# A change to a kernel

A Trainium2 kernel in raw Bass. Each change is traced through the code before it is run; then its result is given, and at the end why.

## The inputs

From the reference program:

~~~python
kernel_name = 'mk_adj_preln_d4_adj_r2_2b8be6'
~~~

The reference program's inputs, by name, type and shape:

~~~text
x: float32 [4096, 128]
adj: float32 [4096, 4096]
L0_gnn_gat_W: float32 [3, 128, 128]
L0_gnn_gat_a: float32 [3, 256, 1]
L0_gnn_edge_Wih: float32 [384, 128]
L0_gnn_edge_Whh: float32 [384, 128]
L0_gnn_edge_bih: float32 [384]
L0_gnn_edge_bhh: float32 [384]
L0_gnn_node_Wih: float32 [384, 128]
L0_gnn_node_Whh: float32 [384, 128]
L0_gnn_node_bih: float32 [384]
L0_gnn_node_bhh: float32 [384]
L1_gnn_weight: float32 [128, 128]
L1_gnn_bias: float32 [128]
L2_gnn_W: float32 [128, 128]
L2_gnn_attn_src: float32 [1, 128]
L2_gnn_attn_dst: float32 [1, 128]
L3_gnn_evals: float32 [4096]
L3_gnn_t: float32 [1]
~~~

## The kernel

This version passes the check below. Parts that the changes do not touch are left out, as marked.

~~~python
from contextlib import ExitStack, nullcontext
import concourse.bass as bass
from concourse import mybir
F32 = mybir.dt.float32
BF16 = mybir.dt.bfloat16
I32 = mybir.dt.int32
ALU = mybir.AluOpType
ACT = mybir.ActivationFunctionType
AX = mybir.AxisListType
P = 128
N = 4096
C = 128
T = N // P
CH = 512
Q = N // CH
B = CH // P
G = T // B
SLOT = B * CH
# ... lines 19 to 24 stand in the diff
STEEP = 2.0 ** 126
NEAR_UNIT = 2.0 ** -64
TINY = 1e-15
MAXNORM = 1.0 - 1e-5
# ... lines 29 to 31 left out
NEG0 = 32
VC = 1 + 3 * 2 * HEADS
class Chain:
    def __init__(self, engine, sem):
        self.engine, self.sem, self.at, self.n = engine, sem, 0, 0
    def __call__(self, instruction):
        self.n += 1
        instruction.then_inc(self.sem, 1)
        self.engine.wait_ge(self.sem, self.at + self.n)
    def also(self, instruction):
        self.n += 1
        instruction.then_inc(self.sem, 1)
    def enter(self, i, per):
        self.kept, self.per = self.at + self.n, per
        self.at, self.n = i * per + self.kept, 0
    def leave(self, times):
        assert self.n == self.per, (self.n, self.per)
        self.at, self.n = self.kept + times * self.per, 0
class Count:
    def __init__(self):
        self.at, self.n = 0, 0
# ... lines 53 to 55 left out
    def enter(self, i, per):
        self.kept, self.per = self.at + self.n, per
        self.at, self.n = i * per + self.kept, 0
    def leave(self, times):
        assert self.n == self.per, (self.n, self.per)
        self.at, self.n = self.kept + times * self.per, 0
def s_flat(s, i):
# ... lines 63 to 70 stand in the diff
            return ctx.enter_context(nc.sbuf_tensor(name, shape, dt))
        def sem(name):
            return ctx.enter_context(nc.semaphore(name))
        banks = [ctx.enter_context(nc.psum_tensor(f"bank{i}", [P, CH], F32)) for i in range(8)]
        arena = sb("arena", [P, 189 * 256])
        def at(kb, *dims, dt=F32):
            n = 1
            for d in dims:
                n *= d
            words = n if dt == F32 else n // 2
            start = int(kb * 256)
            v = arena[:, start:start + words]
            if dt != F32:
                v = v.bitcast(dt)
            if len(dims) == 1:
                return v
            names = "abcd"[:len(dims)]
            return v.rearrange(f"p ({' '.join(names)}) -> p {' '.join(names)}", **dict(zip(names, dims)))
        ring = [at(8 * s, SLOT) for s in range(G)]
        ring_all = at(0, G * SLOT)
        groups = [r.rearrange("p (b i) -> p b i", b=B) for r in ring]
        X = at(64, T, C)
        R = 80
        H = at(R, T, C)
        HT = at(R + 16, N)
        mask_pos = [at(R + 32 + 4 * i, B, CH, dt=BF16) for i in range(2)]
        mask_neg = [at(R + 40 + 4 * i, B, CH, dt=BF16) for i in range(2)]
        ep, dd = at(R + 32, N)[0:4, :], at(R + 50, N)[0:HEADS, :]
        em = at(R + 70, CH)
        slope_p, slope_m = [at(R + 66, CH), at(R + 98, CH)], [at(R + 68, CH), at(R + 100, CH)]
        sums = at(R + 72, N)
        gwT = at(R + 88, HEADS * C)
        V, VR = at(R + 90, T, 2 * HEADS), at(R + 91, T, 2 * HEADS)
        V19 = at(R + 92, T, VC, dt=BF16)
        gw = at(R + 104, HEADS * C)
        NM, DEN = at(R + 105.5, 2, T * HEADS), at(R + 106.25, 2, T * HEADS)
        sup_c = at(R + 107, CH)
        rows = at(R + 80, P)[0:HEADS * T, :]
        e_bc = at(R + 32, 2 * HEADS, HALF)
        no_edge, not_positive_edge = (at(R + 80 + 4 * i, HALF, dt=BF16) for i in range(2))
# ... lines 111 to 121 stand in the diff
        junk = at(R + 86, B, C)
        M1 = at(R + 32, T, C)
        TMP = at(R + 48, T, C)
        ACC = at(R + 64, T, C)
        chunk = at(R + 80, CH)
        src_bc = at(R + 16, N)
        M2 = at(R, T, C)
        acc4, tmp4, h4 = (at(R + 48 + 2 * i, B, C) for i in range(3))
        hT4 = at(R + 54, CH)
        not_positive = [at(R + 82 + 4 * i, HALF, dt=BF16) for i in range(2)]
        masked_src = at(R + 90, HALF)
        dst_all = [at(R + 48, N), at(R + 32, N)]
# ... lines 134 to 137 left out
        not_i = sb("not_i", [P, 15 * P], BF16)
# ... lines 139 to 147 left out
        w2s = sb("w2s", [P, C])
        avec = sb("avec", [P, 4, C])
# ... lines 150 to 152 left out
        ecol = sb("ecol", [P, T, 8])
        flag = sb("flag", [NEG0 + 1, 1])
        flag_i = sb("flag_i", [NEG0 + 1, 1], I32)
        nmx = sb("nmx", [P, G * HEADS])
        nmf = sb("nmf", [P, 3, HEADS * T])
        s = sb("s", [P, 19, T])
        s4 = sb("s4", [P, 13, B])
        bn, mv = sb("bn", [P, B, 6]), sb("mv", [P, B, 2])
# ... lines 161 to 167 stand in the diff
        gat_d = nc.dram_tensor("gat_d", (3 * T, P), F32, kind="Internal").ap()
        names = """const_loaded edges_sloped src_second_broadcast hw_turned hw_turn_copied sums_copied
            support_group_ready first_dst_loaded first_loaded second_broadcast x_added gru_scaled ln_factors
            squares_ready dve_chain signed_chain plain_chain edges_scaled blocks_cleared edge_cols_copied
# ... lines 172 to 195 stand in the diff
        def settle(engine, name):
            engine.sem_inc(S[name], 1)
        block = ctx.enter_context(nc.Block())
        @block.sync
        def _(sp):
            def load(p, i, g, src):
                sp.wait_ge(freed[g], i + (used[p] + 1))
                dst = ring[g] if p == PASS_GATMAX else groups[g]
                sp.dma_start(dst, src).then_inc(loaded[g], 16)
            for k in range(4):
                sp.dma_start(X[:, G * k:G * k + G, :], x_v[:, G * k:G * k + G, :]).then_inc(x_loaded[k], 16)
            for dst, src in ((ident[:], ident_in), (gwT, gatWT), (ga[:], gata), (not_i[:], notI_in)):
# ... lines 208 to 214 stand in the diff
                        with sp.Fori(0, 4) as i:
                            for g in range(G):
                                n = used[p] + half * 8 + g // 4 + 1
                                for slot, dst, src in (
                                        (g % 4, ring[g % 4], natural[:, bass.ds(i * G + g, 1), half * HALF:(half + 1) * HALF]
                                         .rearrange("p r j -> p (r j)")),
# ... lines 221 to 226 stand in the diff
                            for g in range(G):
                                load(p, i + 4 * half, g,
                                     natural[:, bass.ds(i * G + g, 1), half * HALF:(half + 1) * HALF]
                                     .rearrange("p r j -> p (r j)"))
                else:
                    v = streams[p].rearrange("(t p) i -> p t i", p=P)
                    with sp.Fori(0, Q) as q:
                        for g in range(G):
                            load(p, q, g, v[:, B * g:B * g + B, bass.ds(q * CH, CH)])
        @block.gpsimd
        def _(pool):
            pool.memset(ones[:], 1.0).then_inc(S["ones_ready"], 1)
            for name, n in (("logits_used", 3), ("probs_free", 4)):
# ... lines 240 to 250 left out
            pool.dma_start(hT_d, HT).then_inc(S["hT_stored"], 16)
            pool.wait_ge(S["edges_scaled"], 2)
            pool.dma_start(e_d[0:HEADS, :], ep[0:HEADS, :]).then_inc(S["edges_stored"], 16)
# ... lines 254 to 260 stand in the diff
                                   e_d[first_row + h, half * HALF:(half + 1) * HALF].partition_broadcast(P))\
                        .then_inc(S[signal], 16)
            broadcast(0, 0, 0, "e_broadcast")
            with pool.If(any_negative):
# ... lines 265 to 267 left out
            for half in range(2):
                if half:
                    with pool.If(any_negative):
# ... lines 271 to 273 left out
                for part in (2 * half, 2 * half + 1):
                    with pool.Fori(0, 2) as i:
                        for g in range(G):
                            n = 16 * (used[PASS_MAX] + 4 * part + g // 4 + 1)
                            if part in (0, 3):
                                pool.wait_ge(loaded[g % 4], i * 32 + n)
                                settle(pool, "pool_settled")
                                d = ring_all[:, bass.ds(i * (G * P) + (g % 4 * SLOT + g * P), P)]
                                pool.tensor_tensor(d, d, not_i[:, 7 * P:8 * P], ALU.mult).then_inc(S["blocks_cleared"], 1)
                            pool.wait_ge(loaded[4 + g % 4], i * 32 + n)
                            settle(pool, "pool_settled")
                            d = diagonal_blocks(4 + g % 4)
                            m = not_i[:, bass.ds(i * P + (2 * part + 7 - g) * P, P)].unsqueeze(1).broadcast_to([P, B, P])
                            pool.tensor_tensor(d, d, m, ALU.mult).then_inc(S["support_group_ready"], 1)
                            if g == 4:
                                with pool.If(i) if part == 0 else nullcontext():
                                    pool.wait_ge(S["support_copied"], i + (2 * part + 1))
                                    settle(pool, "pool_settled")
                                    pool.dma_start(sup_d[:, bass.ds(i * CH + 2 * part * CH, CH)], sup_c)\
                                        .then_inc(S["support_stored"], 16)
            pool.wait_ge(S["support_copied"], Q + 1)
            pool.dma_start(sup_d[:, Q * CH:], sup_c).then_inc(S["support_stored"], 16)
            pool.wait_ge(S["nm_rows_ready"], 1)
            pool.dma_start(nm_d, rows[:]).then_inc(S["nm_stored"], 16)
# ... lines 298 to 347 stand in the diff
                pool.tensor_tensor(x4, x4, scaled4, ALU.add).then_inc(S["x_added"], 1)
            pool.wait_ge(S["gat_rows_ready"], 1)
            pool.dma_start(gat_d[0:T, :], rows[0:T, :]).then_inc(S["gat_rows_stored"], 16)
            pool.wait_ge(S["gat_rows_stored"], 16)
            for half, signal in enumerate(("src_broadcast", "src_second_broadcast")):
                pool.dma_start(src_bc[:, half * HALF:(half + 1) * HALF],
                               gat_d[half * (T // 2):(half + 1) * (T // 2), :].rearrange("t p -> (t p)").partition_broadcast(P))\
# ... lines 355 to 359 left out
            for piece, signal in ((slice(0, CH), "first_dst_loaded"), (slice(CH, N), "dst_loaded")):
                for h in range(2):
                    pool.dma_start(dst_all[h][:, piece], dst_v[h, piece].partition_broadcast(P)).then_inc(S[signal], 16)
            def sum_weights(q, first):
                for g in range(1, G):
                    pool.wait_ge(S["gat_w_ready"], q * G + (g + 1))
                    if g > 1:
                        pool.wait_ge(S["gat_summed"], q * (G - 1) + (g - 1))
                    elif not first:
                        pool.wait_ge(S["den_summed"], q)
                    settle(pool, "pool_settled")
                    pool.tensor_tensor(w_sum, gat_p[0] if g == 1 else w_sum, gat_p[g % 4], ALU.add)\
                        .then_inc(S["gat_summed"], 1)
# ... lines 373 to 375 left out
            with pool.Fori(0, Q) as q:
                pool.wait_ge(S["ready_to_store"], q + 1)
                settle(pool, "pool_settled")
                pool.dma_start(out_v[:, bass.ds(q * B, B), :], X[:, bass.ds(q * B, B), :]).then_inc(S["out_stored"], 16)
            pool.wait_ge(S["out_stored"], 16 * Q)
        @block.tensor
        def _(pe):
# ... lines 383 to 404 left out
            def product(p, u, stationary, grows=None):
                def product_chunk(q, grows):
                    for g in range(G):
                        pe.wait_ge(loaded[g], q * 16 + 16 * (used[p] + 1))
# ... lines 409 to 413 left out
                        last.then_inc(freed[g], 1)
# ... lines 415 to 440 left out
            with pe.Fori(0, Q) as q:
                for g in range(G):
# ... lines 443 to 449 left out
                    last.then_inc(freed[g], 1)
                pe.wait_ge(S["sums_copied"], q * 2 + 2)
            def add_parts(q, i):
                part = sums[:, bass.ds(q * CH, CH)]
                pe.matmul(banks[2 * i][0:4, :], sel[:, 0:4], part, start=True, stop=True)
                pe.matmul(banks[2 * i + 1][0:3, :], sel[:, 4:7], part, start=True, stop=True).then_inc(S["edges_summed"], 1)
# ... lines 456 to 469 left out
            pe.sem_inc(S["support_copied"], 1)
            with pe.Fori(0, Q) as q:
                pe.wait_ge(S["support_copied"], q + 1)
                for g in range(G):
# ... lines 474 to 477 left out
                    last.then_inc(freed[4 + g % 4], 1)
# ... lines 479 to 481 left out
            def turn_group(k):
# ... lines 483 to 486 left out
                last.then_inc(S["hw_turned"], 1)
            turn_group(0)
            turn_group(1)
            for k in range(G):
                pe.wait_ge(S["hw_turn_copied"], k + 1)
                for t in range(B * k, B * k + B):
                    if t >= 2:
                        pe.wait_ge(S["hw_copied"], t - 1)
                    pe.matmul(banks[1 + t % 2][:, 0:HEADS * C], hT_pair[k % 2][:, (t - B * k) * P:(t - B * k + 1) * P], gw,
                              start=True, stop=True).then_inc(S["hw_ready"], 1)
# ... lines 497 to 518 stand in the diff
                    pe.wait_ge(S["gru_out"], n - 1)
# ... lines 520 to 526 stand in the diff
                pe.matmul(bank[2][:], wx[cell][:, 2 * C:], xin, start=True, stop=True)
                pe.matmul(bank[3][:], wh[cell][:, 2 * C:], HT[:, chunk_q], start=True, stop=True).then_inc(S["gates_done"], 1)
            def turn_gru(q):
                pe.wait_ge(S["gru_out"], min(2 * q + 3, 2 * Q))
                for b in range(B):
                    last = pe.transpose(banks[3][:, b * P:(b + 1) * P], so[q % 2][:, b * P:(b + 1) * P], ident[:])
# ... lines 533 to 539 stand in the diff
                    turn_gru(q - 1)
            turn_gru(Q - 1)
            for k in turn(1):
# ... lines 543 to 555 left out
            def hyperbolic(q, first):
                if not first:
                    pe.wait_ge(S["chunk_evacuated"], q)
                for g in range(G):
# ... lines 560 to 565 left out
                    pe.wait_ge(loaded[g], q * 16 + 16 * (used[PASS_HYP] + 1))
# ... lines 567 to 569 left out
                    last.then_inc(freed[g], 1)
# ... lines 571 to 581 left out
            def attend(q, first):
# ... lines 583 to 594 left out
                pe.wait_ge(S["gat_summed"], q * (G - 1) + (G - 1))
                for b in range(B):
                    last = pe.matmul(banks[3][0:1, :], ones[:], w_sum[:, b, :], start=(b == 0), stop=(b == B - 1))
                last.then_inc(S["den_summed"], 1)
# ... lines 599 to 613 left out
        def _(act):
# ... lines 615 to 621 left out
            def evacuate(q, p, u):
                act.wait_ge(freed[G - 1], q + (used[p] + 2))
                act.activation(chunk, banks[0][:], ACT.Copy).then_inc(S["chunk_evacuated"], 1)
                act.wait_ge(S["chunk_turned"], q + (8 * u + 1))
            for q in range(Q):
                root(0, q)
                if q == 0:
                    act.wait_ge(S["u_ready"], 1)
                    act.activation(U[:], banks[4][:, 0:6], ACT.Copy).then_inc(S["u_ready"], 1)
# ... lines 631 to 634 left out
            act.activation(V.rearrange("p t v -> p (t v)"), banks[5][:, 0:6 * T], ACT.Copy).then_inc(S["v_copied"], 1)
            act.wait_ge(S["sums_cleared"], 1)
            with act.Fori(0, Q) as q:
                act.wait_ge(freed[G - 1], q + 2)
                act.activation(sums[0:VC, bass.ds(q * CH, CH)], banks[3][0:VC, :], ACT.Copy).then_inc(S["sums_copied"], 1)
# ... lines 640 to 661 left out
            for part in range(4):
                with act.Fori(0, 2) as i:
                    for g in range(G):
                        if g % 2 == 0:
                            slot = (g + 1) % 4
                            act.wait_ge(loaded[slot], i * 32 + 16 * (used[PASS_MAX] + 4 * part + (g + 1) // 4 + 1))
                            if part in (0, 3):
                                act.wait_ge(S["blocks_cleared"], i * G + (2 * G * (part // 3) + g + 2))
                            settle(act, "act_settled")
                            act.activation(not_positive_edge, ring[slot], ACT.Relu, bias=ones[:], scale=-STEEP)\
                                .then_inc(S["no_edge_ready"], 1)
                        for h in range(HEADS):
                            k = HEADS * g + h
                            act.wait_ge(S["logits_ready"], i * (G * HEADS) + (2 * part * G * HEADS + k + 1))
                            col = DEN.rearrange("p a n -> p (a n)")[:, bass.ds(i * (G * HEADS) + (2 * part * G * HEADS + k), 1)]
                            act.activation(logits[k % 3], logits[k % 3], ACT.Exp, bias=nmx[:, k:k + 1], scale=-1.0,
                                           accum_out=col).then_inc(S["logits_used"], 1)
                        if g in (1, 6):
                            with act.If(i) if part == 0 else nullcontext():
                                if g == 1:
                                    act.wait_ge(freed[G - 1], i * 2 + (used[PASS_MAX] + 4 * part + 1))
                                    act.activation(sup_c, banks[2][:], ACT.Copy).then_inc(S["support_copied"], 1)
# ... lines 684 to 690 stand in the diff
            act.activation(s_flat(s, 1), s_flat(s, 1), ACT.Exp).then_inc(S["den_scaled"], 1)
            act.wait_ge(S["den_ready"], 1)
            act.activation(nmf[:, 1, :], nmf[:, 1, :], ACT.Ln).then_inc(S["den_scaled"], 1)
            act.wait_ge(S["nm_turned"], 1)
            act.activation(rows[:], banks[0][0:HEADS * T, 0:P], ACT.Copy).then_inc(S["nm_rows_ready"], 1)
# ... lines 696 to 719 stand in the diff
                    act.wait_ge(S["x_added"], q)
                for b in range(B):
                    last = act.activation(x_add[:, b * C:(b + 1) * C], banks[3][:, b * C:(b + 1) * C], ACT.Copy,
                                          scale=dg[:, B * q + b:B * q + b + 1])
                last.then_inc(S["gru_scaled"], 1)
            def relu_chunk(q):
                act.wait_ge(S["ln_factors"], q + 1)
                for b in range(B):
                    t = B * q + b
                    last = act.activation(H[:, t, :], X[:, t, :], ACT.Relu, bias=ln[:, 2, b:b + 1], scale=ln[:, 1, b:b + 1])
# ... lines 730 to 740 left out
            for q in range(Q):
                for cell in range(2):
# ... lines 743 to 746 left out
                    act.activation(gr[cell], bank[0][:], ACT.Tanh, bias=bsum[:, cell, 0:1], scale=0.5).then_inc(S["gate_r"], 1)
                    act.activation(gz[cell], bank[1][:], ACT.Tanh, bias=bsum[:, cell, 1:2], scale=0.5).then_inc(S["gate_z"], 1)
# ... lines 749 to 753 left out
                    act.activation(gn[cell], gt[cell], ACT.Tanh, bias=bi[:, cell, 2:3]).then_inc(S["gate_n"], 1)
# ... lines 755 to 782 left out
            with act.Fori(0, Q) as q:
# ... lines 784 to 786 left out
                act.activation(acc4.rearrange("p b c -> p (b c)"), banks[1][:], ACT.Copy).then_inc(S["chunk_stored"], 1)
# ... lines 788 to 794 left out
                act.activation(hT4, banks[5][:], ACT.Copy).then_inc(S["turn_copied"], 1)
# ... lines 796 to 801 left out
            act.activation(rows[0:T, :], banks[2][0:T, 0:P], ACT.Copy).then_inc(S["gat_rows_ready"], 1)
            for _ in range(2):
                act.sem_inc(S["signs_used"], 1)
            for half in range(2):
                with act.Fori(0, 4) as i:
                    for g in range(G):
                        act.wait_ge(loaded[g], i * 16 + 16 * (used[PASS_GATMAX] + 4 * half + 1))
                        act.wait_ge(S["signs_used"], i * G + (4 * G * half + g + 1))
# ... lines 810 to 812 left out
                        act.wait_ge(S["signs_ready"], i * G + (4 * G * half + g + 1))
                        act.sem_inc(freed[g], 1)
            act.wait_ge(S["gat_cols_turned"], 3)
            act.wait_ge(S["gat_rows_stored"], 16)
            act.activation(rows[0:2 * T, :], banks[2][0:2 * T, 0:P], ACT.Copy).then_inc(S["gat_rows_ready"], 1)
            act.wait_ge(S["first_dst_loaded"], 32)
            def slopes(q, g, first):
                if g >= 4 or not first:
                    act.wait_ge(S["gat_w_free"], q * G + (g - 3))
                    act.wait_ge(S["gat_summed"], q * (G - 1) + (max(g - 4, 1) if g >= 4 else g - 3))
                    settle(act, "act_settled")
                for b in range(B):
                    act.activation(gat_p[g % 4][:, b, :], dst_all[1][:, bass.ds(q * CH, CH)], ACT.Identity, scale=1.0,
                                   bias=s[:, 8, B * g + b:B * g + b + 1]).then_inc(S["gat_slope_ready"], 1)
            def copy_chunk(q):
                act.wait_ge(S["gat_w_free"], q * G + G)
                act.activation(chunk, banks[0][:], ACT.Copy).then_inc(S["chunk_evacuated"], 1)
            def copy_denominators(q):
                act.wait_ge(S["den_summed"], q + 1)
                act.activation(den_c, banks[3][0:1, :], ACT.Copy).then_inc(S["den_out"], 1)
            def store_chunk(q):
# ... lines 834 to 837 left out
                act.activation(s[:, 6, :][:, bass.ds(q * B, B)], banks[4][:, 0:B], ACT.Copy).then_inc(S["acc_used"], 1)
            def attention(q, first, more):
                for g in range(G):
# ... lines 841 to 847 left out
                    flat = gat_p[g % 4].rearrange("p b i -> p (b i)")
                    act.activation(flat, flat, ACT.Exp).then_inc(S["gat_exp_ready"], 1)
# ... lines 850 to 864 left out
            with act.Fori(0, Q // 2) as qq:
                for q in (qq * 2, qq * 2 + 1):
                    act.wait_ge(S["exp_in"], q + 1)
                    flat = TMP[:, bass.ds(q * B, B), :].rearrange("p b c -> p (b c)")
                    act.activation(flat, flat, ACT.Exp).then_inc(S["exp_out"], 1)
# ... lines 870 to 879 left out
            act.activation(s[:, 7, :], s[:, 7, :], ACT.Exp).then_inc(S["exp_out"], 1)
            act.wait_ge(S["exp_out"], Q + 1)
            with act.Fori(0, Q) as q:
                evacuate(q, PASS_SPEC, 2)
                for b in range(B):
                    last = act.activation(M1[:, bass.ds(q * B + b, 1), :].rearrange("p b c -> p (b c)"),
                                          banks[1][:, b * C:(b + 1) * C], ACT.Copy,
                                          scale=s[:, 7, :][:, bass.ds(q * B + b, 1)])
# ... lines 888 to 893 left out
        def _(dve):
# ... lines 895 to 899 left out
            def ts(o, a, s1, s2, op0, op1=ALU.bypass):
                ch(v.tensor_scalar(o, a, s1, s2, op0, op1) if s2 is not None else v.tensor_scalar(o, a, s1, None, op0))
# ... lines 902 to 942 left out
            v.memset(sums, 0.0).then_inc(S["sums_cleared"], 1)
# ... lines 944 to 952 left out
            def clear_diagonal(q, g, link):
                diag_ap = diagonal_blocks(g)
                m = not_i[:, bass.ds(q * P + (7 - g) * P, P)].unsqueeze(1).broadcast_to([P, B, P])
                link(v.tensor_tensor(diag_ap, diag_ap, m, ALU.mult))
            dve.wait_ge(S["first_loaded"], 64)
            with dve.Fori(0, Q) as q:
                ch.enter(q, G)
                for g in range(G):
                    dve.wait_ge(loaded[g], q * 16 + 16)
                    clear_diagonal(q, g, ch)
                    if g >= 2:
                        dve.wait_ge(freed[g - 2], q + 2)
                    else:
                        dve.wait_ge(freed[g + 6], q + 1)
                    v.tensor_scalar(mask_pos[g % 2], groups[g], 0.0, None, ALU.is_gt).then_inc(S["masks_ready"], 1)
# ... lines 968 to 971 left out
            dve.wait_ge(freed[G - 1], Q + 1)
# ... lines 973 to 977 left out
            for q in range(Q):
                cols, plus, minus = slice(q * CH, (q + 1) * CH), banks[2 * (q % 2)], banks[2 * (q % 2) + 1]
# ... lines 980 to 988 left out
            copy_cols(Q - 1)
            dve.wait_ge(S["edge_cols_copied"], Q)
            v.tensor_scalar(ep[0:3, :], ep[0:3, :], -NEAR_UNIT, None, ALU.mult).then_inc(S["edges_scaled"], 1)
# ... lines 992 to 1000 stand in the diff
                dve.wait_ge(S["norms_rooted"], roots())
            def tanhed(ins):
                ins.then_inc(S["tanh_in"], 1)
                dve.wait_ge(S["tanh_out"], tanhs())
            def artanh(s_, a, o):
                x_, x2, lg, se = (s_[:, i, :] for i in (9, 10, 11, 12))
                ts(x_, s_[:, a, :], CLIP, None, ALU.min)
                ts(lg, x_, -1.0, 1.0, ALU.mult, ALU.add)
# ... lines 1009 to 1039 left out
            def maxima_part(part, link, signed):
                half, on_diagonal = part // 2, part in (0, 3)
                if part % 2 == 0 and signed:
                    dve.wait_ge(S["e_broadcast"], 16 * HEADS * (half + 1))
                    dve.wait_ge(S["second_broadcast"], 16 * HEADS * (half + 1))
                elif part % 2 == 0:
                    dve.wait_ge(S["second_broadcast" if half else "e_broadcast"], 16 * HEADS)
                with dve.Fori(0, 2) as i:
                    link.enter(i, (G + 2 * G * HEADS if signed else G // 2) + 1)
                    for g in range(G):
                        half_rows = ring[g % 4]
                        dve.wait_ge(loaded[g % 4], i * 32 + 16 * (used[PASS_MAX] + 4 * part + g // 4 + 1))
                        if on_diagonal:
                            dve.wait_ge(S["blocks_cleared"], i * G + (2 * G * half + g + 1))
                        if g % 2:
                            dve.wait_ge(S["no_edge_ready"], i * (G // 2) + (G * part + (g + 1) // 2))
# ... lines 1056 to 1058 left out
                        for h in range(HEADS):
                            k = HEADS * g + h
                            e_row = e_bc[:, h if signed else half * HEADS + h, :]
                            if signed:
                                if h:
                                    dve.wait_ge(S["logits_ready"], i * (G * HEADS) + (2 * part * G * HEADS + k))
# ... lines 1065 to 1068 left out
                            dve.wait_ge(S["logits_used"], i * (G * HEADS) + (2 * part * G * HEADS + k + 1))
# ... lines 1070 to 1072 left out
                        dve.wait_ge(S["logits_ready"], i * (G * HEADS) + (2 * part * G * HEADS + HEADS * g + HEADS))
                        v.sem_inc(freed[g % 4], 1)
# ... lines 1075 to 1099 left out
            for k in range(G):
                dve.wait_ge(S["hw_turned"], k + 1)
                if k >= 2:
                    dve.wait_ge(S["hw_ready"], B * (k - 1))
# ... lines 1104 to 1166 stand in the diff
                heads_pass(plain_chain, False)
            for q in range(Q):
                for cell in range(2):
                    n, bank = 2 * q + cell, banks[4 * cell:4 * cell + 4]
                    r, z, t_, h_new = gr[cell], gz[cell], gt[cell], gn[cell]
                    dve.wait_ge(S["gate_r"], n + 1)
                    ts(r, r, 0.5, 0.5, ALU.mult, ALU.add)
                    ch(v.scalar_tensor_tensor(t_, bank[3][:], bh[:, cell, 2:3], r, ALU.add, ALU.mult))
# ... lines 1175 to 1177 left out
                    tt(t_, HT[:, q * CH:(q + 1) * CH], h_new, ALU.subtract)
# ... lines 1179 to 1287 left out
            for half in range(2):
                if half:
                    dve.wait_ge(S["src_second_broadcast"], 16)
                with dve.Fori(0, 4) as i:
                    ch.enter(i, G + 1)
                    for g in range(G):
                        dve.wait_ge(S["signs_ready"], i * G + (4 * G * half + g + 1))
# ... lines 1295 to 1297 left out
                        v.sem_inc(S["signs_used"], 1)
# ... lines 1299 to 1312 left out
            def scores(q, g):
                buf = gat_p[g % 4]
                for b in range(B):
                    dve.wait_ge(S["gat_slope_ready"], q * (G * B) + (B * g + b + 1))
                    v.scalar_tensor_tensor(buf[:, b, :], dst_all[0][:, bass.ds(q * CH, CH)], s[:, 0, B * g + b:B * g + b + 1],
                                           buf[:, b, :], ALU.add, ALU.max).then_inc(S["gat_logit_ready"], 1)
            def weights(q, g):
                dve.wait_ge(loaded[g], q * 16 + 16 * (used[PASS_GAT] + 1))
# ... lines 1321 to 1324 left out
                if g:
                    dve.wait_ge(S["gat_w_ready"], q * G + g)
                    v.sem_inc(freed[g - 1], 1)
            def attention(q, more, first=False):
# ... lines 1329 to 1337 left out
                v.sem_inc(freed[G - 1], 1)
# ... lines 1339 to 1371 left out
def kernel(**inputs):
# ... lines 1373 to 1379 left out
    def row(a):
        return np.ascontiguousarray(np.broadcast_to(a.reshape(1, C), (P, C)))
    not_i = np.ones((P, 15 * P), ml_dtypes.bfloat16)
# ... lines 1383 to 1385 left out
    for part in range(3):
# ... lines 1387 to 1412 left out
~~~

## The check

Each version is built for the chip and then run in the instruction-level simulator with its race detector on. The run must end, and the outputs must be finite and agree with the reference within bounds. A version can fail by a data race, a semaphore race, a deadlock, NaN or inf, wrong values, a read of memory that it has not written, or a refusal by the build. The simulator fills memory that was never written with NaN and refuses most reads of bytes that still belong to an earlier tile. The race detector takes semaphore waits and drains, with what follows from them, as order. Queue order serves between TensorE's matmuls and transposes, except in the row-tile case below; on another engine it does not order a compute instruction's write after an earlier compute instruction's read, whatever the distance. It also counts as data races, when nothing orders them, two engines on one PSUM bank and 32-partition quadrant, reads included; two matmuls from different row tiles of one tiling mode into one bank and quadrant; and two Pool instructions in which different Q7 cores both read or both write the same 16 partitions, the cores being counted from each operand's start partition. A wait on an engine's compute instruction covers its earlier compute instructions. Most reads of SBUF or PSUM bytes last written under another tensor's name are refused, padding included.

## Change 1, to the kernel above

~~~diff
--- before.py
+++ after.py
@@ -19,6 +19,8 @@
 HALF = N // 2
 HEADS = 3
 N_LOADS = 18
+STEPS = 2 * T
+HRING = 5
 FAR = 3e38
 BIG = 1e30
 FAR_UNIT = 2.0 ** 64
@@ -63,8 +65,8 @@
     return s[:, 3 * i:3 * i + 3, :].rearrange("p a t -> p (a t)")
 def build(nc, x, adj, adjT, diag, gatW, gatWT, gata, wih, whh, bih, bhh, w1, bias1, w2, att_s, att_d,
           evals, t_in, ident_in, notI_in, sel_in, out):
-    PASS_EDGES, PASS_MAX, PASS_HEADS, PASS_HYP, PASS_GATMAX, PASS_GAT, PASS_SPEC, PASS_BACK = range(8)
-    used = [8 * p + 8 * (p > PASS_MAX) for p in range(8)]
+    PASS_EDGES, PASS_MAX, PASS_HYP, PASS_GATMAX, PASS_GAT, PASS_SPEC, PASS_BACK = range(7)
+    used = [8 * p + 8 * (p > PASS_MAX) for p in range(7)]
     ctx = ExitStack()
     with ctx:
         def sb(name, shape, dt=F32):
@@ -111,11 +113,13 @@
         signed_e = at(R + 88, HALF)
         logits = [at(R + 16, HALF), at(R + 24, HALF), at(R + 96, HALF)]
         hW = at(R + 32, T, HEADS * C)
-        hT_pair = [at(R + 30, CH), at(R + 102, CH)]
-        probs = [at(R + o, B, CH) for o in (80, 88, 96, 0)]
-        nm_c = [at(R + 16 + 6 * i, HEADS, CH) for i in range(2)]
-        att_c = at(R + 28, CH)
-        supT, attT = at(R + 32, N), at(R + 48, N)
+        hT_pair = [at(R + 100, CH), at(R + 102, CH)]
+        probs_at = (R + 80, R + 88, R + 96, R + 0)
+        probs = [at(o, HALF) for o in probs_at]
+        nm_at = ((R + 16, R + 24, R + 8), (40, 48, 56))
+        nm_bc = [[at(o, HALF) for o in row] for row in nm_at]
+        supT = at(R + 32, N)
+        attT = [at(R + 8, HALF), at(R + 56, HALF)]
         gr, gz, gn, gt = ([at(R + 64 + 8 * cell + 2 * i, CH) for cell in range(2)] for i in range(4))
         so = [at(R + 80 + 2 * i, CH) for i in range(2)]
         x_add = at(R + 84, CH)
@@ -161,7 +165,6 @@
         ln = sb("ln", [P, 4, B])
         ones = sb("ones", [P, 1])
         sup_d = nc.dram_tensor("sup_d", (P, CH + N), F32, kind="Internal").ap()
-        attT_d = nc.dram_tensor("attT_d", (P, CH + N), F32, kind="Internal").ap()
         hT_d = nc.dram_tensor("hT_d", (P, N), F32, kind="Internal").ap()
         e_d = nc.dram_tensor("e_d", (2 * HEADS, N), F32, kind="Internal").ap()
         nm_d = nc.dram_tensor("nm_d", (HEADS * T, P), F32, kind="Internal").ap()
@@ -172,24 +175,25 @@
             ln_var ln_sd h_ready tiles_turned turn_copied u_ready v_ready v_copied v19_ready masks_ready
             support_copied support_stored edges_summed edges_ready edges_stored edge_cols_turned flag_ready
             e_broadcast logits_ready logits_used row_max_final den_scaled den_ready nm_turned nm_rows_ready
-            nm_stored nm_used hw_ready hw_copied probs_ready probs_free heads_ready exponents_ready att_copied
+            nm_stored hw_ready hw_copied probs_ready probs_free heads_ready exponents_ready att_copied
             gates_done gate_r gate_z gate_n_in gate_n gru_out gru_turned mx_done mx_copied norms_ready
             norms_rooted tanh_in tanh_out log_in log_out tangent_ready chunk_evacuated chunk_turned
             chunk_stored acc_used gat_cols_turned gat_rows_ready gat_rows_stored src_broadcast gat_max_done
             dst_loaded gat_slope_ready gat_logit_ready gat_exp_ready gat_w_ready gat_w_free signs_ready
             signs_used den_out den_turned exp_in exp_out ready_to_store out_stored ones_ready hT_stored
-            att_stored diagonal_clear last_head_ready gat_summed no_edge_ready den_summed sums_cleared
+            gat_summed no_edge_ready den_summed sums_cleared
             pool_settled pe_settled act_settled dve_settled""".split()
         S = {n: sem(n) for n in names}
         loaded = [sem(f"tile_loaded{i}") for i in range(G)]
         nm_loaded = [sem(f"nm_loaded{i}") for i in range(2)]
+        heads_loaded = [sem(f"heads_loaded{i}") for i in range(HRING)]
         cells_loaded = [sem(f"cells_loaded{i}") for i in range(Q // 2)]
         x_loaded = [sem(f"x_loaded{i}") for i in range(4)]
         freed = [sem(f"tile_freed{i}") for i in range(G)]
         x_v = x.rearrange("(t p) c -> p t c", p=P)
         out_v = out.rearrange("(t p) c -> p t c", p=P)
         natural = adj.rearrange("(r p) j -> p r j", p=P)
-        streams = {PASS_EDGES: adjT, PASS_HEADS: adjT, PASS_HYP: adjT, PASS_GAT: adjT, PASS_SPEC: adj, PASS_BACK: adjT}
+        streams = {PASS_EDGES: adjT, PASS_HYP: adjT, PASS_GAT: adjT, PASS_SPEC: adj, PASS_BACK: adjT}
         def diagonal_blocks(slot):
             step = CH + P
             return arena[:, slot * SLOT:slot * SLOT + B * step].rearrange("p (b k) -> p b k", k=step)[:, :, 0:P]
@@ -208,7 +212,7 @@
                 sp.dma_start(dst, src).then_inc(S["first_loaded"], 16)
             for g in range(G):
                 sp.sem_inc(freed[g], 1)
-            for p in range(8):
+            for p in range(7):
                 if p == PASS_MAX:
                     v = adjT.rearrange("(t p) i -> p t i", p=P)
                     for half in range(2):
@@ -221,6 +225,15 @@
                                         (4 + g % 4, groups[4 + g % 4], v[:, B * g:B * g + B, bass.ds(i * CH + half * 4 * CH, CH)])):
                                     sp.wait_ge(freed[slot], i * 2 + n)
                                     sp.dma_start(dst, src).then_inc(loaded[slot], 16)
+                    for n in range(STEPS):
+                        half, t, slot = n // T, n % T, n % HRING
+                        if n < HRING:
+                            sp.wait_ge(freed[slot], used[PASS_HYP] + 1)
+                        else:
+                            sp.wait_ge(S["heads_ready"], HEADS * (n - HRING + 1))
+                        sp.dma_start(ring[slot], adjT[t * P:(t + 1) * P, half * HALF:(half + 1) * HALF])\
+                            .then_inc(heads_loaded[slot], 16)
+                    sp.wait_ge(S["heads_ready"], HEADS * STEPS)
                 elif p == PASS_GATMAX:
                     for half in range(2):
                         with sp.Fori(0, 4) as i:
@@ -254,7 +267,7 @@
             pool.dma_start(e_d[HEADS:2 * HEADS, :], dd).then_inc(S["edges_stored"], 16)
             pool.wait_ge(S["edges_stored"], 32)
             pool.wait_ge(S["flag_ready"], 1)
-            any_negative = pool.value_load(flag_i[NEG0:NEG0 + 1, 0:1], min_val=0, max_val=N)
+            any_negative = pool.value_load(flag_i[NEG0:NEG0 + 1, 0:1], min_val=0, max_val=1)
             def broadcast(first_row, half, place, signal):
                 for h in range(HEADS):
                     pool.dma_start(e_bc[:, place * HEADS + h, :],
@@ -298,50 +311,23 @@
             pool.wait_ge(S["nm_stored"], 16)
             pool.wait_ge(S["logits_used"], 2 * T * HEADS + 3)
             nm_v = nm_d.rearrange("(h t) p -> h (t p)", h=HEADS)
-            def load_nm(q, i):
+            for half in range(2):
                 for h in range(HEADS):
-                    pool.dma_start(nm_c[i][:, h, :], nm_v[h, bass.ds(q * CH, CH)].partition_broadcast(P))\
-                        .then_inc(nm_loaded[i], 16)
-            def weigh(q, g):
-                k = HEADS * g + HEADS - 1
-                pool.wait_ge(S["probs_ready"], q * (G * HEADS) + (k + 1))
-                pool.wait_ge(S["diagonal_clear"], q * G + (g + 1))
-                settle(pool, "pool_settled")
-                pool.tensor_tensor(probs[k % 4], probs[k % 4], groups[g], ALU.mult).then_inc(S["last_head_ready"], 1)
-            load_nm(0, 0)
-            load_nm(1, 1)
-            def weigh_pair(qq, more):
-                for i in range(2):
-                    q = qq * 2 + i
-                    for g in range(G):
-                        if g == 2:
-                            with pool.If(qq) if i == 0 else nullcontext():
-                                pool.wait_ge(S["att_copied"], q + 2)
-                                settle(pool, "pool_settled")
-                                pool.dma_start(attT_d[:, bass.ds(q * CH, CH)], att_c).then_inc(S["att_stored"], 16)
-                        weigh(q, g)
-                    if more:
-                        pool.wait_ge(S["nm_used"], q + 1)
-                        settle(pool, "pool_settled")
-                        load_nm(q + 2, i)
-            with pool.Fori(0, Q // 2 - 1) as qq:
-                weigh_pair(qq, True)
-            with pool.Fori(Q // 2 - 1, Q // 2) as qq:
-                weigh_pair(qq, False)
-            pool.wait_ge(S["nm_used"], Q)
+                    if half == 0 and h == HEADS - 1:
+                        pool.wait_ge(S["hw_turned"], G)
+                    if half == 1:
+                        pool.wait_ge(freed[5 + h], used[PASS_HYP] + 1)
+                    pool.dma_start(nm_bc[half][h], nm_v[h, half * HALF:(half + 1) * HALF].partition_broadcast(P))\
+                        .then_inc(nm_loaded[half], 16)
+            pool.wait_ge(S["probs_free"], HEADS * T + 4)
             pool.wait_ge(S["hT_stored"], 16)
             pieces = [slice(2 * i * CH, 2 * (i + 1) * CH) for i in range(Q // 2)]
-            for i in range(3):
+            for i in range(Q // 2):
                 pool.dma_start(HT[:, pieces[i]], hT_d[:, pieces[i]]).then_inc(cells_loaded[i], 16)
-            pool.wait_ge(S["att_copied"], Q + 2)
-            pool.dma_start(attT_d[:, Q * CH:], att_c).then_inc(S["att_stored"], 16)
+            pool.wait_ge(S["probs_free"], HEADS * STEPS + 4)
             pool.wait_ge(S["support_stored"], 16 * Q)
             for i in range(Q // 2):
                 pool.dma_start(supT[:, pieces[i]], sup_d[:, CH + 2 * i * CH:CH + 2 * (i + 1) * CH]).then_inc(cells_loaded[i], 16)
-                if i == 0:
-                    pool.wait_ge(S["att_stored"], 16 * Q)
-                    pool.dma_start(HT[:, pieces[3]], hT_d[:, pieces[3]]).then_inc(cells_loaded[3], 16)
-                pool.dma_start(attT[:, pieces[i]], attT_d[:, CH + 2 * i * CH:CH + 2 * (i + 1) * CH]).then_inc(cells_loaded[i], 16)
             for q in range(Q):
                 pool.wait_ge(S["gru_scaled"], q + 1)
                 x4, scaled4 = X[:, B * q:B * q + B, :], x_add.rearrange("p (b c) -> p b c", b=B)
@@ -497,22 +483,13 @@
                 if k + 2 < G:
                     turn_group(k + 2)
             pe.wait_ge(S["hw_copied"], T)
-            for _ in range(2):
-                pe.sem_inc(S["att_copied"], 1)
-            with pe.Fori(0, Q // 2) as qq:
-                for i in range(2):
-                    q = qq * 2 + i
-                    pe.wait_ge(S["att_copied"], q + 1)
-                    for k in range(G * HEADS):
-                        g, h = k // HEADS, k % HEADS
-                        if h < HEADS - 1:
-                            pe.wait_ge(S["heads_ready"], q * (G * (HEADS - 1)) + ((HEADS - 1) * g + h + 1))
-                        else:
-                            pe.wait_ge(S["last_head_ready"], q * G + (g + 1))
-                        for b in range(B):
-                            last = pe.matmul(banks[i][:], hW[:, B * g + b, h * C:(h + 1) * C], probs[k % 4][:, b, :],
-                                             start=(k == 0 and b == 0), stop=(k == G * HEADS - 1 and b == B - 1))
-                        last.then_inc(S["probs_free"], 1)
+            for k in range(HEADS * STEPS):
+                half, t, h = k // (HEADS * T), k // HEADS % T, k % HEADS
+                pe.wait_ge(S["heads_ready"], k + 1)
+                for b in range(B):
+                    last = pe.matmul(banks[B * half + b][:], hW[:, t, h * C:(h + 1) * C], probs[k % 4][:, b * CH:(b + 1) * CH],
+                                     start=(t == 0 and h == 0), stop=(t == T - 1 and h == HEADS - 1))
+                last.then_inc(S["probs_free"], 1)
             def gates(q, cell):
                 n = 2 * q + cell
                 if q:
@@ -520,7 +497,10 @@
                     if cell == 0 and q >= 2:
                         pe.wait_ge(S["gru_scaled"], q - 1)
                 bank, chunk_q = banks[4 * cell:4 * cell + 4], slice(q * CH, (q + 1) * CH)
-                xin = (supT, attT)[cell][:, chunk_q]
+                if q == 0:
+                    pe.wait_ge(S["att_copied"], cell + 1)
+                half, part = q // B, slice(q % B * CH, (q % B + 1) * CH)
+                xin = supT[:, chunk_q] if cell == 0 else attT[half][:, part]
                 for gate in range(2):
                     pe.matmul(bank[gate][:], wx[cell][:, gate * C:(gate + 1) * C], xin, start=True, stop=False)
                     pe.matmul(bank[gate][:], wh[cell][:, gate * C:(gate + 1) * C], HT[:, chunk_q], start=False, stop=True)
@@ -533,7 +513,7 @@
                 last.then_inc(S["gru_turned"], 1)
             for q in range(Q):
                 if q % 2 == 0:
-                    pe.wait_ge(cells_loaded[q // 2], 48)
+                    pe.wait_ge(cells_loaded[q // 2], 32)
                 gates(q, 0)
                 gates(q, 1)
                 if q:
@@ -684,7 +664,7 @@
                                 else:
                                     act.wait_ge(S["support_stored"], i * 16 + 2 * part * 16)
                                     settle(act, "act_settled")
-            act.wait_ge(freed[G - 1], used[PASS_HEADS] + 1)
+            act.wait_ge(freed[G - 1], used[PASS_HYP] + 1)
             act.activation(sup_c, banks[2][:], ACT.Copy).then_inc(S["support_copied"], 1)
             act.wait_ge(S["row_max_final"], 1)
             act.activation(s_flat(s, 0), s_flat(s, 0), ACT.Exp).then_inc(S["den_scaled"], 1)
@@ -696,24 +676,25 @@
             for t in range(T):
                 act.wait_ge(S["hw_ready"], t + 1)
                 act.activation(hW[:, t, :], banks[1 + t % 2][:, 0:HEADS * C], ACT.Copy).then_inc(S["hw_copied"], 1)
-            with act.Fori(0, Q // 2) as qq:
-                for i in range(2):
-                    q = qq * 2 + i
-                    for k in range(G * HEADS):
-                        act.wait_ge(S["exponents_ready"], q * (G * HEADS * B) + B * (k + 1))
-                        flat = probs[k % 4].rearrange("p b i -> p (b i)")
-                        act.activation(flat, flat, ACT.Exp).then_inc(S["probs_ready"], 1)
-                        if k == 4:
-                            with act.If(qq) if i == 0 else nullcontext():
-                                act.wait_ge(S["probs_free"], q * (G * HEADS) + 4)
-                                act.activation(att_c, banks[1 - i][:], ACT.Copy, scale=1.0 / HEADS)\
-                                    .then_inc(S["att_copied"], 1)
-                        if k == 16:
-                            with act.If(qq) if i == 0 else nullcontext():
-                                act.wait_ge(S["att_stored"], q * 16)
-                                settle(act, "act_settled")
-            act.wait_ge(S["probs_free"], Q * G * HEADS + 4)
-            act.activation(att_c, banks[1][:], ACT.Copy, scale=1.0 / HEADS).then_inc(S["att_copied"], 1)
+            act.wait_ge(S["flag_ready"], 1)
+            signed = act.value_load(flag_i[NEG0:NEG0 + 1, 0:1], min_val=0, max_val=1)
+            def copy_heads(half):
+                act.wait_ge(S["probs_free"], HEADS * T * (half + 1) + 4)
+                for b in range(B):
+                    last = act.activation(attT[half][:, b * CH:(b + 1) * CH], banks[B * half + b][:], ACT.Copy, scale=1.0 / HEADS)
+                last.then_inc(S["att_copied"], 1)
+            for k in range(HEADS * STEPS):
+                half, t, h = k // (HEADS * T), k // HEADS % T, k % HEADS
+                if t == 0 and h == 0:
+                    act.wait_ge(nm_loaded[half], 16 * HEADS)
+                act.wait_ge(S["exponents_ready"], k + 1)
+                act.wait_ge(S["probs_free"], k + 1)
+                plain, own = nm_at[half][h] * 256, probs_at[k % 4] * 256
+                act.activation(probs[k % 4], arena[:, bass.ds(signed * (own - plain) + plain, HALF)], ACT.Exp,
+                               bias=ecol[:, t, h:h + 1]).then_inc(S["probs_ready"], 1)
+                if k == HEADS * (T + 4):
+                    copy_heads(0)
+            copy_heads(1)
             def scale_chunk(q):
                 act.wait_ge(S["gru_turned"], q + 1)
                 if q:
@@ -992,9 +973,10 @@
             v.tensor_scalar(dd, dd, -NEAR_UNIT, None, ALU.mult).then_inc(S["edges_scaled"], 1)
             at_count = slice(NEG0, NEG0 + 1)
             ch(v.tensor_reduce(flag[at_count, :], sums[at_count, :], AX.X, ALU.max))
+            ts(flag[at_count, :], flag[at_count, :], 1.0, None, ALU.min)
             v.tensor_copy(flag_i[at_count, :], flag[at_count, :]).then_inc(S["flag_ready"], 1)
             dve.wait_ge(S["flag_ready"], 1)
-            any_negative = dve.value_load(flag_i[NEG0:NEG0 + 1, 0:1], min_val=0, max_val=N)
+            any_negative = dve.value_load(flag_i[NEG0:NEG0 + 1, 0:1], min_val=0, max_val=1)
             roots, tanhs, logs = Count(), Count(), Count()
             def rooted(ins):
                 ins.then_inc(S["norms_ready"], 1)
@@ -1104,63 +1086,29 @@
                 v.tensor_copy(hT_pair[k % 2], banks[3 + k % 2][:]).then_inc(S["hw_turn_copied"], 1)
             dve.wait_ge(S["hw_ready"], T)
             dve.wait_ge(S["probs_free"], 4)
-            LAST = G * HEADS
-            def exponents(q, qq, i, k, link, signed):
-                g, h = k // HEADS, k % HEADS
-                nm, buf = nm_c[i], probs[k % 4]
-                if k == 0:
-                    dve.wait_ge(nm_loaded[i], qq * (16 * HEADS) + 16 * HEADS)
-                if h == 0:
-                    dve.wait_ge(loaded[g], q * 16 + 16 * (used[PASS_HEADS] + 1))
-                    clear_diagonal(q, g, link)
-                    v.sem_inc(S["diagonal_clear"], 1)
-                dve.wait_ge(S["probs_free"], q * LAST + (k + 1))
-                settle(dve, "dve_settled")
-                if signed:
-                    for b in range(B):
-                        link(v.tensor_scalar(buf[:, b, :], groups[g][:, b, :], 0.0,
-                                             ecol[:, B * g + b, 4 + h:5 + h], ALU.is_lt, ALU.mult))
-                    link(v.tensor_tensor(buf, buf, nm[:, h, :].unsqueeze(1).broadcast_to([P, B, CH]), ALU.add))
-                for b in range(B):
-                    v.tensor_scalar(buf[:, b, :], buf[:, b, :] if signed else nm[:, h, :],
-                                    ecol[:, B * g + b, h:h + 1], 0.0,
-                                    ALU.add, ALU.min).then_inc(S["exponents_ready"], 1)
-                if k == LAST - 1:
-                    dve.wait_ge(S["exponents_ready"], q * (LAST * B) + LAST * B)
-                    v.sem_inc(S["nm_used"], 1)
-            def weigh(q, k):
-                g, h = k // HEADS, k % HEADS
-                if h < HEADS - 1:
-                    dve.wait_ge(S["probs_ready"], q * LAST + (k + 1))
-                    v.tensor_tensor(probs[k % 4], probs[k % 4], groups[g], ALU.mult).then_inc(S["heads_ready"], 1)
-                elif g:
-                    dve.wait_ge(S["heads_ready"], q * (G * (HEADS - 1)) + (HEADS - 1) * (g + 1))
-                    dve.wait_ge(S["last_head_ready"], q * G + g)
-                    v.sem_inc(freed[g - 1], 1)
-            def free_last_group(q):
-                dve.wait_ge(S["last_head_ready"], q * G + G)
-                v.sem_inc(freed[G - 1], 1)
-            def heads_pair(qq, link, signed, more):
-                for i in range(2):
-                    q = qq * 2 + i
-                    for k in range(LAST):
-                        weigh(q, k)
-                        if k + 2 < LAST:
-                            exponents(q, qq, i, k + 2, link, signed)
-                        elif i == 0:
-                            exponents(q + 1, qq, 1, k + 2 - LAST, link, signed)
-                        elif more:
-                            exponents(q + 1, qq + 1, 0, k + 2 - LAST, link, signed)
-                    free_last_group(q)
+            def signed_exponents(k, half, t, h, tile, link):
+                buf = probs[k % 4]
+                if t == 0 and h == 0:
+                    dve.wait_ge(nm_loaded[half], 16 * HEADS)
+                dve.wait_ge(S["probs_free"], k + 1)
+                link(v.tensor_scalar(buf, tile, 0.0, ecol[:, t, 4 + h:5 + h], ALU.is_lt, ALU.mult))
+                v.tensor_tensor(buf, buf, nm_bc[half][h], ALU.add).then_inc(S["exponents_ready"], 1)
             def heads_pass(link, signed):
-                for k in range(2):
-                    exponents(0, 0, 0, k, link, signed)
-                per = 2 * G * (1 + signed * HEADS * (B + 1))
-                with dve.Fori(0, Q // 2 - 1) as qq:
-                    link.enter(qq, per)
-                    heads_pair(qq, link, signed, True)
-                link.leave(Q // 2 - 1)
-                heads_pair(Q // 2 - 1, link, signed, False)
+                if not signed:
+                    v.sem_inc(S["exponents_ready"], HEADS * STEPS)
+                for n in range(STEPS):
+                    half, t, tile = n // T, n % T, ring[n % HRING]
+                    dve.wait_ge(heads_loaded[n % HRING], 16 * (n // HRING + 1))
+                    if t // (T // 2) == half:
+                        d = tile[:, t % (T // 2) * P:(t % (T // 2) + 1) * P]
+                        link(v.tensor_tensor(d, d, not_i[:, 7 * P:8 * P], ALU.mult))
+                    for h in range(HEADS):
+                        k = HEADS * n + h
+                        if signed:
+                            signed_exponents(k, half, t, h, tile, link)
+                        dve.wait_ge(S["probs_ready"], k + 1)
+                        v.scalar_tensor_tensor(probs[k % 4], probs[k % 4], 1.0, tile, ALU.min, ALU.mult)\
+                            .then_inc(S["heads_ready"], 1)
             with dve.If(any_negative):
                 heads_pass(signed_chain, True)
             with dve.Else():
~~~

### Trace

1. Hunks in order.
 - Constants: STEPS = 64, HRING = 5.
 - Pass list: PASS_HEADS goes, and `used` has 7 entries.
 - Arena views: hT_pair moves to R+100 and R+102. probs become flat HALF rows. nm_bc lies at R+16, R+24, R+8 and, for half 1, at 40, 48, 56. attT lies at R+8 and R+56.
 - attT_d goes.
 - Semaphores: four names go, five `heads_loaded` come. `streams` loses one entry.
 - SP: 64 tile loads after PASS_MAX.
 - Pool: flag range 0..1; the multiply loop goes; nm, HT and supT loads are reordered.
 - PE: 192 head steps into banks 0..7; gates read attT and wait `att_copied`; `cells_loaded` 48 becomes 32.
 - ACT: `used` index; Exp at a register offset; copy_heads.
 - DVE: flag clamped; new heads_pass.

2. Pass counts. Before, `used` was 0, 8, 24, 32 and so on, with PASS_HEADS at 24. Now PASS_HYP is 24. The heads phase uses neither `loaded` nor `freed`, so PASS_HYP inherits the numbers PASS_HEADS had. The sup_c wait `freed[G - 1], used[PASS_HYP] + 1` is still 25. All later passes drop by 8 on both the loading and the waiting side. The counts agree.

3. Tile ring. Slots 0..4 cover 0..40 KB, and nm_bc[1] covers 40..64 KB, so they are disjoint. Loads n = 0..4 wait freed[slot] >= 25, the value PASS_MAX leaves. n = 5 waits heads_ready >= 3, which is tile 0's three products. n = 63 waits 177 = 3*59, so tile 58 in the same slot 3 is finished. DVE waits `16 * (n // HRING + 1)`: 16 for n = 0 and 208 for n = 63, the thirteenth load of slot 3. One DMA per slot semaphore is in flight, which answers the DMA skill page's warning about shared semaphores. Afterwards SP waits heads_ready 192 before PASS_HYP refills any slot. Can ACT still be reading slots 5..7 then? Each product waits on probs_ready, so ACT's reads are covered.

4. Diagonal. Tile n holds rows t*P and columns of `half`. The condition `t // (T // 2) == half` picks t = 0..15 for half 0 and t = 16..31 for half 1, at column t%16*P. The mask slice not_i 7P:8P is the one Pool already uses on natural diagonal blocks. `link` waits for the write before the products read it.

5. nm loads. R+16 and R+24 are logits[0] and [1]; Pool has waited logits_used for 192+3. R+8 lies in H; is H still being transposed? `pool.wait_ge(S["hw_turned"], G)` precedes that load. turn_group's source is in lines left out, but all eight turns are over by this wait. Half 1 waits freed[5+h] >= 25, the end of PE's support reads. Each nm_loaded reaches 48, and both readers wait for the whole total, 16*HEADS. Pool issues half 1 before it waits for probs_free, so ACT at k = 96 cannot be stranded.

6. probs against hT_pair. probs[2] is R+96..R+104 and contains both hT_pair buffers at R+100 and R+102. Can k = 2 overwrite one that PE still reads? ACT has waited hw_ready for every t up to 32 while copying hW, and DVE waits `hw_ready, T`. Both paths close it. gw begins at R+104, outside. DVE's hT_pair write over logits[2] follows ACT's den_scaled work through the nm chain; the exact DVE waits are partly left out, and the old hT_pair[1] lay on the same logits buffer.

7. probs[0] overlaps rows at R+80. ACT, or DVE when signed, waits nm_loaded[0], which follows nm_stored and so the read of rows. probs[3] at R+0 is in H, covered by hw_ready. Reuse: k = 4 waits probs_free >= 5, the initial 4 plus PE's step 0; k = 191 waits 192, which is step 187. That is four steps back, the same buffer. Good.

8. Unsigned release: `v.sem_inc(S["exponents_ready"], HEADS * STEPS)`. A bare increment does not show that prior DVE work completed. What DVE work could still touch probs? The last visible write is hT_pair, and the waits on hw_ready pass through PE reading it. ACT's own hw_ready waits cover it too. Old uses of R+80..R+96 by maxima are behind logits and den waits.

9. ACT operand. `signed * (own - plain) + plain` gives plain for 0 and own for 1, where own is the output buffer. At k = 3, half 0, own is 80 KB and plain 96 KB, so the factor is negative, yet the results stay in the arena for both values. The flag is clamped by min with 1.0 through ch before conversion, and ACT waits flag_ready. DVE's and Pool's existing value_load reads the same element. Offsets are integers. ecol[:, t, h:h+1] is a [P,1] bias, legal for activation.

10. Arithmetic. Old: exp(min(nm + e, 0)) times tile. New: min(exp(nm + e), 1) times tile. These are equal in exact terms, because exp is increasing; an overflow is clamped to 1 before the product. The signed path still adds (tile<0)*ecol[4+h] and nm, then the bias. In-place DVE and ACT steps alternate through exponents_ready and probs_ready.

11. PE. k = 0 starts banks 0..3; k = 95 stops them. k = 96 starts banks 4..7; k = 191 stops them. Each group has its own bank of 512 fp32, as the PSUM skill page requires. Banks 1 and 2 were read by ACT for hW, and PE waits hw_copied 32. Bank 0's rows copy is earlier in ACT; banks 3 and 4 were copied by DVE before hw_turn_copied.

12. copy_heads(0) comes after ACT's k = 108 and waits probs_free 100, so k = 0..95 are complete. PE is then in banks 4..7, with no collision. It writes R+8, formerly nm_bc[0][2], whose last reads precede those products. Could this wait deadlock? It needs heads_ready 96 only, and ACT has already issued those. copy_heads(1) waits 196, so hW at R+56 is dead.

13. HT loads at 100: R+16..R+32 held nm_bc[0][0..1], finished at k = 95. supT loads at 196 over hW. cells_loaded gets HT plus supT = 32, matching the new wait. Gates: cell 0 waits att_copied 1 before banks 0..3, cell 1 waits 2 before banks 4..7; exactly two increments exist.

14. New overlap: attT[0] at R+8..R+16 is H tiles 16..31, which relu_chunk(4..7) rewrites. attT[0]'s last reader is gates(3, 1). relu_chunk(4) waits ln_factors 5, which depends on chunk 4's GRU results, later in PE order. Closed. attT[1] ends at R+64, where the gate buffers begin.

15. Removed waits: nm_used, diagonal_clear, last_head_ready and att_stored have no reader in the printed lines. The semaphore count rises by one.

16. Weighing. No failing order was found. The riskiest access is ACT's register-offset read of nm_bc[1] in ring slots, which SP refills; `sp.wait_ge(S["heads_ready"], HEADS * STEPS)` closes it. Residual doubts are the builder's treatment of the negative factor and unseen lines around H. The forecast is a pass.

Verdict before the run: it passes the check (chance of passing: 77 in 100).

### Result

The version produced NaN or inf.

~~~text
NonfiniteError: dt.float32@arena_set:R[Activation_tmp_5180][[48384, 128], [1, 2048]]_acted has 37658 nonfinite elements, 14.365386962890625%
~~~

## Trying a fix

The message names the Exp result: an activation on `arena` through a register offset, 128 rows (pitch 48384 = 189 * 256) by 2048 = HALF, with 37658 of 262144 values nonfinite. That is the heads `act.activation(..., ACT.Exp, bias=ecol[:, t, h:h + 1])`. The old code took the minimum of nm + e and 0 before Exp. The change takes Exp first and applies `ALU.min` with 1.0 only in the later product. Pairs without an edge are not bounded by the row maximum, so their sums can overflow. Step 10 saw the overflow but trusted the later clamp, while the infinity is already stored. The signed path shares that Exp and the slip. A repair must bound the complete sum before Exp; DVE can do so for both paths, with adjacency tiles and ring kept.

~~~diff
--- before.py
+++ after.py
@@ -677,6 +677,4 @@
                 act.wait_ge(S["hw_ready"], t + 1)
                 act.activation(hW[:, t, :], banks[1 + t % 2][:, 0:HEADS * C], ACT.Copy).then_inc(S["hw_copied"], 1)
-            act.wait_ge(S["flag_ready"], 1)
-            signed = act.value_load(flag_i[NEG0:NEG0 + 1, 0:1], min_val=0, max_val=1)
             def copy_heads(half):
                 act.wait_ge(S["probs_free"], HEADS * T * (half + 1) + 4)
@@ -685,12 +683,6 @@
                 last.then_inc(S["att_copied"], 1)
             for k in range(HEADS * STEPS):
-                half, t, h = k // (HEADS * T), k // HEADS % T, k % HEADS
-                if t == 0 and h == 0:
-                    act.wait_ge(nm_loaded[half], 16 * HEADS)
                 act.wait_ge(S["exponents_ready"], k + 1)
-                act.wait_ge(S["probs_free"], k + 1)
-                plain, own = nm_at[half][h] * 256, probs_at[k % 4] * 256
-                act.activation(probs[k % 4], arena[:, bass.ds(signed * (own - plain) + plain, HALF)], ACT.Exp,
-                               bias=ecol[:, t, h:h + 1]).then_inc(S["probs_ready"], 1)
+                act.activation(probs[k % 4], probs[k % 4], ACT.Exp).then_inc(S["probs_ready"], 1)
                 if k == HEADS * (T + 4):
                     copy_heads(0)
@@ -1087,27 +1079,29 @@
             dve.wait_ge(S["hw_ready"], T)
             dve.wait_ge(S["probs_free"], 4)
-            def signed_exponents(k, half, t, h, tile, link):
-                buf = probs[k % 4]
+            def exponents(k, link, signed):
+                n, h = k // HEADS, k % HEADS
+                half, t, tile, buf = n // T, n % T, ring[n % HRING], probs[k % 4]
                 if t == 0 and h == 0:
                     dve.wait_ge(nm_loaded[half], 16 * HEADS)
-                dve.wait_ge(S["probs_free"], k + 1)
-                link(v.tensor_scalar(buf, tile, 0.0, ecol[:, t, 4 + h:5 + h], ALU.is_lt, ALU.mult))
-                v.tensor_tensor(buf, buf, nm_bc[half][h], ALU.add).then_inc(S["exponents_ready"], 1)
-            def heads_pass(link, signed):
-                if not signed:
-                    v.sem_inc(S["exponents_ready"], HEADS * STEPS)
-                for n in range(STEPS):
-                    half, t, tile = n // T, n % T, ring[n % HRING]
+                if h == 0:
                     dve.wait_ge(heads_loaded[n % HRING], 16 * (n // HRING + 1))
                     if t // (T // 2) == half:
                         d = tile[:, t % (T // 2) * P:(t % (T // 2) + 1) * P]
                         link(v.tensor_tensor(d, d, not_i[:, 7 * P:8 * P], ALU.mult))
-                    for h in range(HEADS):
-                        k = HEADS * n + h
-                        if signed:
-                            signed_exponents(k, half, t, h, tile, link)
-                        dve.wait_ge(S["probs_ready"], k + 1)
-                        v.scalar_tensor_tensor(probs[k % 4], probs[k % 4], 1.0, tile, ALU.min, ALU.mult)\
-                            .then_inc(S["heads_ready"], 1)
+                dve.wait_ge(S["probs_free"], k + 1)
+                if signed:
+                    link(v.tensor_scalar(buf, tile, 0.0, ecol[:, t, 4 + h:5 + h], ALU.is_lt, ALU.mult))
+                    link(v.tensor_tensor(buf, buf, nm_bc[half][h], ALU.add))
+                v.tensor_scalar(buf, buf if signed else nm_bc[half][h], ecol[:, t, h:h + 1], 0.0,
+                                ALU.add, ALU.min).then_inc(S["exponents_ready"], 1)
+            def heads_pass(link, signed):
+                for k in range(2):
+                    exponents(k, link, signed)
+                for k in range(HEADS * STEPS):
+                    if k + 2 < HEADS * STEPS:
+                        exponents(k + 2, link, signed)
+                    dve.wait_ge(S["probs_ready"], k + 1)
+                    v.scalar_tensor_tensor(probs[k % 4], probs[k % 4], 1.0, ring[k // HEADS % HRING], ALU.min, ALU.mult)\
+                        .then_inc(S["heads_ready"], 1)
             with dve.If(any_negative):
                 heads_pass(signed_chain, True)
~~~

Every Exp input is now at most 0, on both paths, so Exp cannot overflow. `exponents_ready` still totals 192. Looking two heads ahead needs `probs_free` k + 3, which PE step k - 2 supplies, and DVE has already issued that product. The nm reads precede the products that release their buffers. DVE is now the first writer of probs; `nm_loaded` and `hw_ready` should cover that. Faults in the later GRU overlaps, hidden by this one, remain the main risk. Chance of passing: 77 in 100.

The patched version passed the check.

The run bears out the overflow: with the sum bounded before the heads' Exp, the check passes; no chip run was made. The patch cures the fault but gives up ACT's register-offset read and puts one DVE operation per head step back on both paths. The product's `ALU.min` with 1.0 is left redundant. One run takes one branch of `dve.If(any_negative)`, so the other is not proven.

## Why change 1 failed

The check's rule decides: a version fails by NaN or inf, and here an instruction's own result counted, before any later clamp or mask. The removed DVE `ALU.add, ALU.min` with 0.0 had protected Exp, holding each result to at most 1.

On a chip (not run) min(inf, 1) is 1 by the code, and a zero in the tile then gives 0. The Trainium skill's page on ScalarE activation tables sends large inputs to a saturation cubic without giving Exp's value, but a large result clamps alike. Likely only the checker objects.

The trace in hindsight. Step 10 went wrong. It says the two forms "are equal in exact terms, because exp is increasing; an overflow is clamped to 1 before the product". It closed the overflow on the final value, without asking whether the intermediate may be nonfinite. The check's list of failures names "NaN or inf" without limiting it to the outputs.

The removed `ALU.add, ALU.min` with 0.0 suggested that positive exponents could occur, and the product with `tile` follows Exp, so non-edges go through Exp unmasked. Nothing printed bounds their exponent below the overflow point; its actual size rests on inputs that are not printed, so the risk was visible but not its extent.

Step 16 then ranked the register-offset read as the riskiest access and left overflow out of its doubts. The patched version drops that read at the same time as it bounds the sum, so its pass alone does not clear the read; the message, which reports nonfinite results of the Exp, points to the overflow.

Step 2 says too much with "uses neither `loaded` nor `freed`": the first five tile loads and the `nm` loads of half 1 wait on `freed`, as steps 3 and 5 say. The heads phase increments neither, so the counts still agree.

To carry over. When a clamp moves from before an Exp to after it, check the largest argument over masked elements too: where the check refuses nonfinite intermediates, a later min or a product with zero does not excuse an overflow.
